# A change to a kernel

A Trainium2 kernel in raw Bass. Each change is traced through the code before it is run; then its result is given, and at the end why.

## The inputs

The reference program's inputs, by name, type and shape:

~~~text
x: float32 [4096, 128]
adj: float32 [4096, 4096]
L0_gnn_kernel: float32 [128, 128]
L0_gnn_bias: float32 [128]
L0_gnn_beta: float32 [4096]
L0_ffn_Wr: float32 [128, 64]
L0_ffn_br: float32 [64]
L0_ffn_W1: float32 [64, 128, 256]
L0_ffn_b1: float32 [64, 256]
L0_ffn_W2: float32 [64, 256, 128]
L0_ffn_b2: float32 [64, 128]
~~~

## The kernel

This version passes the check below. Parts that the changes do not touch are left out, as marked.

~~~python
from contextlib import ExitStack
import numpy as np
import concourse.bass as bass
from concourse import mybir
ALU = mybir.AluOpType
ACT = mybir.ActivationFunctionType
AX_X = mybir.AxisListType.X
F32 = mybir.dt.float32
F32R = mybir.dt.float32r
BF16 = mybir.dt.bfloat16
I32 = mybir.dt.int32
U32 = mybir.dt.uint32
P = 128
N = 4096
D = 128
H = 256
E = 64
K = 2
EPS = 1e-5
HC = H // P
TILES = N // P
GT = 4
NT = 2 * GT
GN = GT * P
GROUPS = N // GN
CJ = 4
CHUNKS = TILES // CJ
ROW = D + 4
ANSWER = D
PAD_DMAS = 8
PAD_RUN = 8
PAD_BLOCKS = P // PAD_RUN // PAD_DMAS
PADS = ((0, 0, 1, 0, 1, 0, 0, 1), (0, 1, 0, 1, 1, 1, 1, 0))
EXPERT_ROWS = N
NO_ANSWER = 1 << 20
SKIP = 1 << 21
B1_COL = H + HC * D
B2_COL = B1_COL + HC
WCOLS = B2_COL + 1
QUAD = 4
SLOTS = 8
SP_SLOTS = 4
BUFS, DEEP = 2, 4
EARLY = 2 * SLOTS
REST_CAP = N * K // P + E
OCTETS = (EARLY + REST_CAP) // SLOTS
SPLIT = 7
FIRST_SPLITS = (5, 6)
PARTS = 3
RING = 5
BATCHES = ((4, 4), (8, 4), (12, 8), (20, 8), (28, 4), (0, 4))
X_BEFORE = (1, 3, 4, 6)
OUT_CH = 4
OUT_STEPS = TILES // OUT_CH
def batch_of(j):
    return next(b for b, (first, count) in enumerate(BATCHES) if first <= j < first + count)
def half_made(b):
    return sum(count // 2 for _, count in BATCHES[:b])
def dve_half(b):
    first, count = BATCHES[b]
    return range(first, first + count // 2)
def act_half(b):
    first, count = BATCHES[b]
    return range(first + count // 2, first + count)
def z_made(j):
    b = batch_of(j)
    if j in dve_half(b):
        return "dve", half_made(b) + j - dve_half(b)[0] + 1
    return "act", half_made(b) + j - act_half(b)[0] + 1
def chunk_order(g):
    return [k for k in range(CHUNKS) if k != g] + [g]
def chunk_no(g, k):
    return g * CHUNKS + k
def is_split(g, k):
    return k < SPLIT if g > 0 else k in FIRST_SPLITS
def split_no(g, k):
    return len(FIRST_SPLITS) + (g - 1) * SPLIT + k if g > 0 else FIRST_SPLITS.index(k)
def chunk_of_split(m):
    if m < len(FIRST_SPLITS):
        return chunk_no(0, FIRST_SPLITS[m])
    m -= len(FIRST_SPLITS)
    return chunk_no(m // SPLIT + 1, m % SPLIT)
def slot_of(g, k):
    return chunk_no(g, k) % RING
def landed(g, k):
    return 16 * (chunk_no(g, k) // RING + 1)
def all_scattered(g):
    return (g // 2 + 1) * GT * K * 16
def lone_wait(eng, semaphore, value, passed):
    eng.wait_ge(semaphore, value)
    eng.sem_inc(passed, 1)
class Steps:
    def __init__(self, eng, sem):
        self.eng, self.sem, self.n = eng, sem, 0
    def after(self, instruction):
        instruction.then_inc(self.sem, 1)
        self.n += 1
        self.eng.wait_ge(self.sem, self.n)
def program(nc, x, adj_t, gnn_w, gnn_b, beta, wr, br, w_pack, out):
    rows = nc.dram_tensor("dispatched_rows", [E * EXPERT_ROWS, ROW], F32).ap()
    y_tok = nc.dram_tensor("expert_answers", [N * K, D], F32).ap()
    with ExitStack() as ctx:
        def sb(name, shape, dt=F32):
            return ctx.enter_context(nc.sbuf_tensor(name, shape, dt))
        def sem(name):
            return ctx.enter_context(nc.semaphore(name))
        def psum(name, cols):
            return ctx.enter_context(nc.psum_tensor(name, [P, cols], F32))
# ... lines 109 to 117 left out
        wrow_ps = spare_bank
        early_ps = spare_bank
        xt_ps = [rank_bank, spare_bank]
        up_ps = agg_ps
# ... lines 122 to 132 left out
        gnn_b_sb = sb("gnn_b_sb", [P, D])
        wr_sb = sb("wr_sb", [P, E])
        br_sb = sb("br_sb", [P, E])
        beta_sb = sb("beta_sb", [P, TILES])
        ident = sb("ident", [P, P])
        last_row = sb("last_row", [P, P])
        before = sb("before", [P, P], BF16)
        ones_b = sb("ones_b", [P, P], BF16)
        ones_f = sb("ones_f", [P, P])
        iota_e = sb("iota_e", [P, E])
        iota_back = sb("iota_back", [P, 1])
        iota_part = sb("iota_part", [P, 1])
        answer_tab = sb("answer_tab", [P, TILES, K])
        eps_sb = sb("eps_sb", [P, 1])
        pad_rows = sb("pad_rows", [P, PAD_RUN * ROW])
        stats = sb("stats", [P, NT, 6])
        mv = sb("mv", [P, NT, 2])
        stats0 = sb("stats0", [P, 2, NT, 6])
        mv0 = sb("mv0", [P, TILES, 2])
# ... lines 152 to 175 left out
        spare = sb("spare", [P, E])
# ... lines 177 to 182 left out
        own_spare = sb("own_spare", [P, E])
        in_use, expert, first, latest, wanted, taken_row, start_row, again = (
            sb(name, [P, 1])[:] for name in ("in_use", "expert", "first", "latest", "wanted", "taken_row", "start_row", "again"))
# ... lines 186 to 192 left out
        handled = sb("handled", [P, E])
        own_handled = sb("own_handled", [P, E])
        held = sb("held", [P, 1])[:]
        base = sb("base", [P, 1])[:]
# ... lines 197 to 199 left out
        def in_ring(cols, pattern, **sizes):
            nonlocal taken
            taken += cols
            assert taken <= RING * CJ * GN
            return ring[:, taken - cols:taken].rearrange(pattern, **sizes)
        w_sb = in_ring(SLOTS * WCOLS, "p (s c) -> p s c", s=SLOTS)
# ... lines 206 to 248 left out
        rank_done = sem("rank_done")
        diff_ready = sem("diff_ready")
        ex_ready = sem("ex_ready")
        slots_ready = sem("slots_ready")
        scattered = [sem(f"scattered{b}") for b in range(2)]
        early_total_done = sem("early_total_done")
        early_list_ready = sem("early_list_ready")
        early_list_turned = sem("early_list_turned")
        early_table_ready = sem("early_table_ready")
        total_done = sem("total_done")
        list_ready = sem("list_ready")
        list_turned = sem("list_turned")
        table_ready = sem("table_ready")
        skip_ready = sem("skip_ready")
        tile_in = [sem(f"tile_in{s}") for s in range(SLOTS)]
        x_turned = sem("x_turned")
        xt_ready = sem("xt_ready")
        up_done = sem("up_done")
        h_ready = sem("h_ready")
# ... lines 268 to 275 left out
        def quads_in_use(eng):
            return eng.value_load(table[1:2, 0:1], min_val=REST_CAP // 2 // QUAD, max_val=(EARLY + REST_CAP) // QUAD)
        def load_starts(engine, starts, first, tiles):
            return nc.values_load_multi_w_load_instructions(
                starts[0:1, bass.ds(first, tiles)], engines=[engine], min_val=0, max_val=E * EXPERT_ROWS - P)[1]
        def wait_scattered_before_last(eng):
            eng.wait_ge(scattered[GROUPS % 2], all_scattered(GROUPS - 2))
            eng.wait_ge(scattered[(GROUPS - 1) % 2], all_scattered(GROUPS - 3))
        def wait_all_scattered(eng):
            eng.wait_ge(scattered[GROUPS % 2], all_scattered(GROUPS - 2))
            eng.wait_ge(scattered[(GROUPS - 1) % 2], all_scattered(GROUPS - 1))
        def load_weights(eng, start, s):
            eng.dma_start(w_sb[:, s], w_pack[bass.ds(start // EXPERT_ROWS, 1)].rearrange("a p c -> (a p) c")).then_inc(tile_in[s], 16)
        def load_rows(eng, start, s):
            eng.dma_start(xin[:, s], rows[bass.ds(start, P), :]).then_inc(tile_in[s], 16)
        def load_tile(eng, start, s):
            load_weights(eng, start, s)
            load_rows(eng, start, s)
        def ahead(eng, turn, half, quads, steps):
            start, end = half * QUAD, half * QUAD + QUAD
            alike = end - max(distance for distance, _ in steps)
            def run(tiles, with_next):
                for s in tiles:
                    for distance, step in steps:
                        n = s + distance
                        if n < end or with_next:
                            if n < SLOTS:
                                step(turn, n)
                            else:
                                step(turn + 1, n - SLOTS)
# ... lines 306 to 313 left out
        SP, ACTIVATION = mybir.EngineType.SP, mybir.EngineType.Activation
        def group(g):
            return slice(g * GT, g * GT + GT)
        block = ctx.enter_context(nc.Block())
        @block.sync
        def _(sp):
            x_tiles = x.rearrange("(p t) f -> p t f", p=P)
            def load_x(b):
                first, count = BATCHES[b]
                sp.dma_start(x_sb[:, first:first + count], x_tiles[:, first:first + count]).then_inc(x_in[b], 16)
            load_x(0)
            def load_chunk(g, k):
                before_n = chunk_no(g, k) - RING
                if before_n >= 0:
                    before_g, before_k = before_n // CHUNKS, before_n % CHUNKS
                    if is_split(before_g, before_k):
                        sp.wait_ge(lo_ready, split_no(before_g, before_k) + 1)
                    else:
                        sp.wait_ge(chunk_used, before_n + 1)
                s = slot_of(g, k)
                sp.dma_start(adj_sb[:, s], adj_t[g, chunk_order(g)[k]]).then_inc(adj_in[s], 16)
            for k in range(CHUNKS):
                load_chunk(0, k)
# ... lines 337 to 339 left out
                if k == 1:
                    sp.wait_ge(bias_zero, 1)
                    sp.dma_start(gnn_w_sb[:], gnn_w).then_inc(params_in, 16)
                    sp.dma_start(beta_sb[:], beta).then_inc(params_in, 16)
                    sp.dma_start(gnn_b_sb[P - 1:P, :], gnn_b.partition_broadcast(1)).then_inc(params_in, 16)
                    sp.dma_start(wr_sb[:], wr).then_inc(params_in, 16)
                    sp.dma_start(br_sb[:], br.partition_broadcast(P)).then_inc(params_in, 16)
            sp.wait_ge(consts, 1)
            blocks = rows.rearrange("(e s r) c -> e s (r c)", e=E, r=PAD_RUN)
            padded = 0
            for g in range(1, GROUPS):
                for k in range(CHUNKS):
                    load_chunk(g, k)
                    for _ in range(PADS[g - 1][k] if g <= len(PADS) else 0):
                        start = padded // PAD_BLOCKS % 2 * E
                        sp.dma_start(blocks[:, padded:padded + PAD_BLOCKS],
                                     pad_rows[start:start + E, None, :].to_broadcast([E, PAD_BLOCKS, PAD_RUN * ROW])).then_inc(prefilled, 16)
                        padded += PAD_BLOCKS
            assert padded == P // PAD_RUN
            def next_tile(start, turn, s):
                sp.wait_ge(down_done, turn * SLOTS + (s + 1 + DEEP))
                load_tile(sp, start, s)
            sp.wait_ge(early_table_ready, 1)
            starts = load_starts(SP, early_table, 0, SP_SLOTS)
            for s in range(SP_SLOTS):
                load_weights(sp, starts[s], s)
            wait_scattered_before_last(sp)
            for s in range(SP_SLOTS):
                load_rows(sp, starts[s], s)
            starts = load_starts(SP, early_table, SLOTS, SP_SLOTS)
            for s in range(SP_SLOTS):
                next_tile(starts[s], 0, s)
            sp.wait_ge(table_ready, 1)
            quads = quads_in_use(sp)
            wait_all_scattered(sp)
            with sp.Fori(1, OCTETS - 1) as turn:
                with sp.If(turn * 2 + 2 < quads):
                    starts = load_starts(SP, table, turn * SLOTS + (SLOTS - EARLY), SP_SLOTS)
                    for s in range(QUAD):
                        next_tile(starts[s], turn, s)
                    with sp.If(turn * 2 + 3 < quads):
                        for s in range(QUAD, SP_SLOTS):
                            next_tile(starts[s], turn, s)
            for s in range(SLOTS):
                sp.wait_ge(y_out[s], ((quads + (1 if s < QUAD else 0)) // 2) * 16)
            answers = y_tok.rearrange("(p t k) f -> p t k f", p=P, k=K)
            for c in range(OUT_STEPS):
                sp.dma_start(y_in[:, c * OUT_CH:(c + 1) * OUT_CH], answers[:, c * OUT_CH:(c + 1) * OUT_CH]).then_inc(y_back[c], 16)
            for c in range(OUT_STEPS):
                sp.wait_ge(o_ready, c + 1)
                sp.dma_start(out.rearrange("(p t) f -> p t f", p=P)[:, c * OUT_CH:(c + 1) * OUT_CH],
                             x_sb[:, c * OUT_CH:(c + 1) * OUT_CH]).then_inc(stored, 16)
            sp.wait_ge(stored, 16 * OUT_STEPS)
        @block.gpsimd
        def _(pool):
# ... lines 395 to 398 left out
            pool.memset(gnn_b_sb[:], 0.0).then_inc(bias_zero, 1)
            pool.memset(ident[:], 0.0)
            pool.memset(last_row[:], 0.0)
            pool.memset(before[:], 0.0)
            pool.memset(ones_f[:], 1.0)
            pool.memset(seen[:], 0.0)
            own.after(pool.memset(payload[:, :, :, :, ANSWER + 1:ROW], 0.0))
            pool.affine_select(out=ident[:], in_=ident[:], compare_op=ALU.not_equal, fill=1.0, base=0,
                               pattern=[[-1, P]], channel_multiplier=1)
            pool.affine_select(out=last_row[:], in_=last_row[:], compare_op=ALU.not_equal, fill=1.0, base=1 - P,
                               pattern=[[0, P]], channel_multiplier=1)
            pool.affine_select(out=before[:], in_=before[:], compare_op=ALU.is_ge, fill=1.0, base=0,
                               pattern=[[-1, P]], channel_multiplier=1)
            pool.iota(iota_e[:], [[1, E]], base=0, channel_multiplier=0, allow_small_or_imprecise_dtypes=True)
            pool.iota(iota_back[:], [[0, 1]], base=-P, channel_multiplier=1, allow_small_or_imprecise_dtypes=True)
            pool.iota(iota_part[:], [[0, 1]], base=0, channel_multiplier=1, allow_small_or_imprecise_dtypes=True)
            pool.iota(answer_tab[:], [[K, TILES], [1, K]], base=0, channel_multiplier=TILES * K,
                      allow_small_or_imprecise_dtypes=True)
            own.after(pool.memset(pad_rows[:], 0.0))
            pool.memset(pad_rows[:].rearrange("p (r c) -> p r c", r=PAD_RUN)[:, :, ANSWER:ANSWER + 1], float(NO_ANSWER))
            own.after(pool.tensor_copy(gnn_wd[:, D:D + 1], last_row[:, 0:1]))
            pool.sem_inc(consts, 1)
            def low_z(b):
                first, count = BATCHES[b]
                pool.wait_ge(z_hi_ready, b + 1)
                for t in range(first, first + count, GT):
                    quad = slice(t, t + GT)
                    pool.tensor_tensor(z_lo[:, quad, :], z_sb[:, quad, :], z_hi[:, quad, :].bitcast(F32),
                                       ALU.subtract).then_inc(z_lo_ready, 1)
            for b in range(len(BATCHES)):
                low_z(b)
            def dispatch(g):
# ... lines 431 to 444 left out
                for t in range(GT):
                    for k in range(K):
                        pool.indirect_dma_start(rows, bass.IndirectOffsetOnAxis(ap=slot[:, b, t, k:k + 1], axis=0),
                                                payload[:, b, t, k, :], None).then_inc(scattered[b], 16)
            for g in range(GROUPS):
                dispatch(g)
            pool.wait_ge(table_ready, 1)
            quads = quads_in_use(pool)
            with pool.Fori(0, OCTETS) as turn:
                for half in range(2):
                    with pool.If(turn * 2 + half < quads):
                        for s in range(half * QUAD, half * QUAD + QUAD):
                            lone_wait(pool, y_ready, turn * SLOTS + (s + 1 + DEEP), passed)
                            pool.indirect_dma_start(y_tok, bass.IndirectOffsetOnAxis(ap=ans[:, s:s + 1], axis=0),
                                                    y_sb[:, s, :], None, bounds_check=N * K - 1,
                                                    oob_is_err=False).then_inc(y_out[s], 16)
        @block.scalar
        def _(act):
# ... lines 463 to 465 left out
            def root_z(b):
                first, count = BATCHES[b]
                act.wait_ge(var0, b + 1)
                nc.scalar.activation(root0[:, first:first + count], mv0[:, first:first + count, 1], ACT.Sqrt,
                                     bias=eps_sb[:]).then_inc(std0, 1)
            def make_z(b):
                act.wait_ge(shift0, b + 1)
                for t in act_half(b):
                    nc.scalar.activation(z_sb[:, t, 0:D - 1], x_sb[:, t, 0:D - 1], ACT.Identity,
                                         bias=shift0_sb[:, t:t + 1], scale=rstd0[:, t:t + 1]).then_inc(z_by_act, 1)
            def high_z(b):
                first, count = BATCHES[b]
                act.wait_ge(z_by_act, half_made(b + 1))
                act.wait_ge(z_by_dve, half_made(b + 1))
                nc.scalar.copy(z_hi[:, first:first + count, :], z_sb[:, first:first + count, :]).then_inc(z_hi_ready, 1)
            root_z(0)
            for b in range(len(BATCHES)):
# ... lines 483 to 486 left out
            def round_chunk(g, k):
                if g == GROUPS:
                    return
                act.wait_ge(adj_in[slot_of(g, k)], landed(g, k))
                m = split_no(g, k)
                if m >= PARTS:
                    act.wait_ge(chunk_used, chunk_of_split(m - PARTS) + 1)
                nc.scalar.copy(high[:, m % PARTS], adj_sb[:, slot_of(g, k)]).then_inc(hi_ready, 1)
            def copy_agg(g):
                act.wait_ge(chunk_used, (g + 1) * CHUNKS)
                nc.scalar.copy(agg_sb[:], agg_ps[g % 2][:]).then_inc(agg_copied, 1)
            def root(g):
                act.wait_ge(var1, g + 1)
                nc.scalar.activation(std[:, 0:GT], mv[:, 0:GT, 1], ACT.Sqrt, bias=eps_sb[:]).then_inc(std1, 1)
            def normalise(g):
                act.wait_ge(shift_ready, g + 1)
                if g >= 2:
                    act.wait_ge(scattered[g % 2], all_scattered(g - 2))
                for t in range(GT):
                    last = nc.scalar.activation(payload[:, g % 2, t, :, 0:D],
                                                x_sb[:, g * GT + t:g * GT + t + 1, :].to_broadcast([P, K, D]), ACT.Identity,
                                                bias=shift[:, t:t + 1], scale=rstd[:, t:t + 1])
                last.then_inc(z1_ready, 1)
            def copy_z1t(g):
                act.wait_ge(z1_turned, g + 1)
                nc.scalar.copy(z1t[:], turn_ps[:]).then_inc(z1t_ready, 1)
            for k in FIRST_SPLITS:
                round_chunk(0, k)
            for k in range(PARTS):
                round_chunk(1, k)
            for g in range(1, GROUPS):
                copy_agg(g - 1)
                round_chunk(g, 3)
                root(g - 1)
                round_chunk(g, 4)
                normalise(g - 1)
                round_chunk(g, 5)
                copy_z1t(g - 1)
                round_chunk(g, 6)
                for k in range(PARTS):
                    round_chunk(g + 1, k)
            copy_agg(GROUPS - 1)
            root(GROUPS - 1)
            normalise(GROUPS - 1)
            copy_z1t(GROUPS - 1)
            act.wait_ge(early_list_turned, 1)
            nc.scalar.copy(early_table[:], early_ps[0:1, E:E + EARLY]).then_inc(early_table_ready, 1)
            act.wait_ge(early_table_ready, 1)
            starts = load_starts(ACTIVATION, early_table, SP_SLOTS, SLOTS - SP_SLOTS)
            for s in range(SP_SLOTS, SLOTS):
                load_weights(act, starts[s - SP_SLOTS], s)
            wait_scattered_before_last(act)
            for s in range(SP_SLOTS, SLOTS):
                load_rows(act, starts[s - SP_SLOTS], s)
            act.wait_ge(diff_ready, 1)
            nc.scalar.activation(ex[:], diff[:], ACT.Exp).then_inc(ex_ready, 1)
            act.sem_inc(y_ready, DEEP)
            def copy_y(turn, s):
                act.wait_ge(down_done, turn * SLOTS + (s + 1 + DEEP))
                nc.scalar.copy(y_sb[:, s, :], down_ps[s % DEEP][:, 0:D]).then_inc(y_ready, 1)
            starts = load_starts(ACTIVATION, early_table, SLOTS + SP_SLOTS, SLOTS - SP_SLOTS)
            for s in range(SLOTS):
                copy_y(0, s)
                if s >= SP_SLOTS:
                    load_tile(act, starts[s - SP_SLOTS], s)
            act.wait_ge(table_ready, 1)
            quads = quads_in_use(act)
            wait_all_scattered(act)
            def copy_octet(turn):
                for half in range(2):
                    with act.If(turn * 2 + half < quads):
                        for s in range(half * QUAD, half * QUAD + QUAD):
                            copy_y(turn, s)
            with act.Fori(1, OCTETS - 1) as turn:
                with act.If(turn * 2 + 3 < quads):
                    starts = load_starts(ACTIVATION, table, turn * SLOTS + (SLOTS + SP_SLOTS - EARLY), SLOTS - SP_SLOTS)
                    for s in range(SLOTS):
                        copy_y(turn, s)
# ... lines 565 to 576 left out
        def _(dve):
            own = Steps(dve, dve_own)
            v = nc.vector
            def spread_x(b):
                first, count = BATCHES[b]
                dve.wait_ge(x_in[b], 16)
                for t in range(count):
                    last = v.bn_stats(stats0[:, b % 2, t, :], x_sb[:, first + t, :])
                own.after(last)
                for t in range(count):
                    last = v.bn_aggr(mv0[:, first + t, :], stats0[:, b % 2, t, :])
                last.then_inc(var0, 1)
            def make_z(b):
                first, count = BATCHES[b]
                tiles = slice(first, first + count)
                dve.wait_ge(std0, b + 1)
                own.after(v.reciprocal(rstd0[:, tiles], root0[:, tiles]))
                v.scalar_tensor_tensor(out=shift0_sb[:, tiles], in0=mv0[:, tiles, 0], scalar=-1.0, in1=rstd0[:, tiles],
                                       op0=ALU.mult, op1=ALU.mult).then_inc(shift0, 1)
                for t in dve_half(b):
                    v.tensor_scalar(z_sb[:, t, 0:D - 1], x_sb[:, t, 0:D - 1], mv0[:, t, 0:1], rstd0[:, t:t + 1],
                                    ALU.subtract, ALU.mult).then_inc(z_by_dve, 1)
            spread_x(0)
            for b in range(len(BATCHES)):
# ... lines 601 to 603 left out
            def low_part(g, k):
                if g == GROUPS:
                    return
                m = split_no(g, k)
                dve.wait_ge(hi_ready, m + 1)
                v.tensor_tensor(low[:, m % PARTS], adj_sb[:, slot_of(g, k)], high[:, m % PARTS].bitcast(F32),
                                ALU.subtract).then_inc(lo_ready, 1)
            def residual(g):
                dve.wait_ge(gnn_done, g + 1)
# ... lines 613 to 624 left out
            def shifts(g):
                dve.wait_ge(std1, g + 1)
                own.after(v.reciprocal(rstd[:, 0:GT], std[:, 0:GT]))
                v.scalar_tensor_tensor(out=shift[:], in0=mv[:, 0:GT, 0], scalar=-1.0, in1=rstd[:, 0:GT],
                                       op0=ALU.mult, op1=ALU.mult).then_inc(shift_ready, 1)
            def add_diag(g):
                k = CHUNKS - 1
                dve.wait_ge(adj_in[slot_of(g, k)], landed(g, k))
                for t in range(GT):
                    own_rows = adj_sb[:, slot_of(g, k), t, t * P:(t + 1) * P]
                    v.scalar_tensor_tensor(out=own_rows, in0=ident[:], scalar=beta_sb[:, g * GT + t:g * GT + t + 1], in1=own_rows,
                                           op0=ALU.mult, op1=ALU.add).then_inc(diag_added, 1)
            def choose(g):
                dve.wait_ge(logits_done, g + 1)
                own.after(v.tensor_tensor(logits[:], logit_ps, br_sb[:, None, :].to_broadcast([P, GT, E]), ALU.add))
                for t in range(GT):
                    last = v.max(top[:, g * GT + t, :], logits[:, t, :])
                own.after(last)
                for t in range(GT):
                    last = v.max_index(top_i[:, t, :], top[:, g * GT + t, :], logits[:, t, :])
                own.after(last)
                own.after(v.tensor_tensor(hot[:], iota_e[:, None, None, :].to_broadcast([P, GT, K, E]),
                                          top_i[:, :, 0:K].to_broadcast([P, GT, K, E]), ALU.is_equal))
                if g > 1:
                    dve.wait_ge(seen_ready, g - 1)
                v.tensor_tensor(mask[:, g % 2], hot[:, :, 0, :], hot[:, :, 1, :], ALU.add).then_inc(mask_ready, 1)
            def place(g):
                dve.wait_ge(rank_done, g + 1)
                for k in range(K):
                    last = v.tensor_tensor(work[:, :, k, :], hot[:, :, k, :], rank_ps, ALU.mult)
                own.after(last)
                own.after(v.tensor_reduce(rank[:], work[:], AX_X, ALU.add))
                v.scalar_tensor_tensor(out=slot[:, g % 2], in0=top_i[:, :, 0:K], scalar=float(EXPERT_ROWS),
                                       in1=rank[:], op0=ALU.mult, op1=ALU.add).then_inc(slots_ready, 1)
            dve.wait_ge(consts, 1)
            dve.wait_ge(wrow_done, 1)
            own.after(v.tensor_tensor(gnn_wd[:, 0:D], gnn_w_sb[:], wrow_ps[:, 0:D], ALU.subtract))
            v.tensor_tensor(gnn_wd[:, 0:D], gnn_wd[:, 0:D], gnn_b_sb[:], ALU.add).then_inc(wd_ready, 1)
            for k in FIRST_SPLITS:
# ... lines 664 to 667 left out
            for g in range(1, GROUPS):
                residual(g - 1)
                low_part(g, 3)
                shifts(g - 1)
                low_part(g, 4)
                low_part(g, 5)
                low_part(g, 6)
                add_diag(g)
                choose(g - 1)
                low_part(g + 1, 0)
                place(g - 1)
                low_part(g + 1, 1)
                low_part(g + 1, 2)
            residual(GROUPS - 1)
            shifts(GROUPS - 1)
            dve.wait_ge(early_total_done, 1)
            own.after(v.tensor_copy(cnt_i[:], early_ps[:, 0:E]))
            own.after(v.tensor_scalar(tiles_i[:], cnt_i[:], 7, None, ALU.logical_shift_right))
            own.after(v.tensor_copy(tiles_f[:], tiles_i[:]))
            own.after(v.tensor_tensor_scan(upto[:], tiles_f[:], ones_f[:, 0:E], 0.0, ALU.add, ALU.mult))
            own.after(v.tensor_scalar(capped[:], upto[:], float(EARLY), None, ALU.min))
            early_total = capped[:, E - 1:E]
            v.tensor_copy(handled[:, 0:1], capped[:, 0:1])
            v.tensor_tensor(handled[:, 1:E], capped[:, 1:E], capped[:, 0:E - 1], ALU.subtract)
            v.tensor_scalar(skip_tab[:, 0:EARLY], iota_e[:, 0:EARLY], early_total, float(SKIP), ALU.is_ge, ALU.mult)
            v.tensor_scalar(past[:], capped[:], iota_part[:], None, ALU.is_le)
            v.tensor_tensor(in_use, iota_part[:], early_total, ALU.is_lt)
            own.after(v.scalar_tensor_tensor(out=lw[:], in0=capped[:], scalar=iota_part[:], in1=capped[:], op0=ALU.is_le, op1=ALU.mult))
            v.tensor_reduce(expert, past[:], AX_X, ALU.add)
            own.after(v.tensor_reduce(first, lw[:], AX_X, ALU.max))
            own.after(v.tensor_scalar(wanted, iota_part[:], first, float(P), ALU.subtract, ALU.mult))
            own.after(v.scalar_tensor_tensor(out=start_row, in0=expert, scalar=float(EXPERT_ROWS), in1=wanted,
                                             op0=ALU.mult, op1=ALU.add))
            v.tensor_copy(early_lst[:, 1:2], in_use)
            v.tensor_tensor(early_lst[:, 0:1], start_row, in_use, ALU.mult).then_inc(early_list_ready, 1)
            choose(GROUPS - 1)
            place(GROUPS - 1)
            v.tensor_tensor(diff[:], top[:, :, 1], top[:, :, 0], ALU.subtract).then_inc(diff_ready, 1)
            dve.wait_ge(total_done, 1)
            v.tensor_scalar(spare[:], last_ps[:, 0:E], float(-P), 0.0, ALU.add, ALU.max)
            own.after(v.tensor_scalar(cnt_i[:], last_ps[:, 0:E], float(P - 1), None, ALU.add))
            own.after(v.tensor_scalar(tiles_i[:], cnt_i[:], 7, None, ALU.logical_shift_right))
            own.after(v.tensor_copy(tiles_f[:], tiles_i[:]))
            own.after(v.tensor_tensor(tiles_f[:], tiles_f[:], handled[:], ALU.subtract))
            own.after(v.tensor_tensor_scan(upto[:], tiles_f[:], ones_f[:, 0:E], 0.0, ALU.add, ALU.mult))
            total = upto[:, E - 1:E]
            v.tensor_scalar(past[:], upto[:], iota_part[:], None, ALU.is_le)
            v.scalar_tensor_tensor(out=lw[:], in0=upto[:], scalar=iota_part[:], in1=upto[:], op0=ALU.is_le, op1=ALU.mult)
            v.tensor_tensor(in_use, iota_part[:], total, ALU.is_lt)
            own.after(v.tensor_scalar(q_i[:, 0:1], total, float(EARLY + QUAD - 1), None, ALU.add))
            v.tensor_scalar(q_i[:, 1:2], q_i[:, 0:1], 2, None, ALU.logical_shift_right)
            own.after(v.tensor_reduce(expert, past[:], AX_X, ALU.add))
            v.tensor_reduce(first, lw[:], AX_X, ALU.max)
            v.scalar_tensor_tensor(out=own_handled[:], in0=iota_e[:], scalar=expert, in1=handled[:], op0=ALU.is_equal, op1=ALU.mult)
            own.after(v.scalar_tensor_tensor(out=own_spare[:], in0=iota_e[:], scalar=expert, in1=spare[:], op0=ALU.is_equal, op1=ALU.mult))
            v.tensor_reduce(latest, own_spare[:], AX_X, ALU.add)
            own.after(v.tensor_reduce(held, own_handled[:], AX_X, ALU.add))
            own.after(v.tensor_tensor(base, first, held, ALU.subtract))
            own.after(v.tensor_scalar(wanted, iota_part[:], base, float(P), ALU.subtract, ALU.mult))
            own.after(v.tensor_tensor(taken_row, wanted, latest, ALU.min))
            own.after(v.scalar_tensor_tensor(out=start_row, in0=expert, scalar=float(EXPERT_ROWS), in1=taken_row,
                                             op0=ALU.mult, op1=ALU.add))
            v.tensor_tensor(lst[:, 0:1], start_row, in_use, ALU.mult)
            v.tensor_copy(lst[:, 1:2], q_i[:, 1:2])
            own.after(v.tensor_tensor(again, wanted, taken_row, ALU.subtract))
            own.after(v.tensor_scalar(again, again, float(-P), in_use, ALU.add, ALU.mult))
            own.after(v.tensor_scalar(again_diag[:], ident[:], again, None, ALU.mult))
            dve.sem_inc(list_ready, 1)
            dve.wait_ge(list_turned, 1)
            v.tensor_copy(table[:], last_ps[0:2, 0:P]).then_inc(table_ready, 1)
            v.tensor_scalar(skip_tab[:, EARLY:EARLY + P], last_ps[:, P:2 * P], iota_back[:], float(SKIP), ALU.is_gt, ALU.mult).then_inc(skip_ready, 1)
            dve.wait_ge(ex_ready, 1)
            own.after(v.tensor_scalar(den[:], ex[:], 1.0, None, ALU.add))
            own.after(v.reciprocal(den[:], den[:]))
            v.tensor_copy(gates[:, :, 0], den[:])
            own.after(v.tensor_tensor(gates[:, :, 1], ex[:], den[:], ALU.mult))
            dve.sem_inc(gates_done, 1)
            dve.wait_ge(skip_ready, 1)
            dve.sem_inc(xt_ready, BUFS)
            dve.sem_inc(h_ready, BUFS)
            quads = quads_in_use(dve)
            def copy_xt(turn, s):
                dve.wait_ge(x_turned, turn * SLOTS + (s + 1 + BUFS))
                dve.wait_ge(up_done, turn * SLOTS + (s + 1))
                v.tensor_copy(xt_sb[:, s % 2, :], xt_ps[s % 2][:, 0:P]).then_inc(xt_ready, 1)
            def relu(turn, s):
                if not isinstance(turn, int) or turn > 0:
                    dve.wait_ge(y_out[s], turn * 16)
                v.tensor_tensor(ans[:, s:s + 1], xin[:, s, ANSWER:ANSWER + 1],
                                skip_tab[:, bass.ds(turn * SLOTS + s, 1)], ALU.add)
                dve.wait_ge(up_done, turn * SLOTS + (s + 1 + BUFS))
                dve.wait_ge(down_done, turn * SLOTS + (s + 1))
                for c in range(HC):
                    last = v.tensor_scalar(h_sb[:, s % DEEP, c, :], up_ps[s % 2][:, c * P:(c + 1) * P],
                                           w_sb[:, s, B1_COL + c:B1_COL + c + 1], 0.0, ALU.add, ALU.max)
                last.then_inc(h_ready, 1)
            steps = [(1, relu), (3, copy_xt)]
# ... lines 765 to 767 left out
            copy_xt(0, 2)
            for half in range(2):
                ahead(dve, 0, half, None, steps)
            with dve.Fori(1, OCTETS) as turn:
                for half in range(2):
                    with dve.If(turn * 2 + half < quads):
                        ahead(dve, turn, half, quads, steps)
            for c in range(OUT_STEPS):
                tiles = range(c * OUT_CH, (c + 1) * OUT_CH)
# ... lines 777 to 785 left out
        def _(pe):
            mm = nc.tensor.matmul
            def warm(products, where):
                for _ in range(products):
                    mm(where[:, 0:512], ones_b[:], ones_b[:, None, :].to_broadcast([P, GT, P]), start=True, stop=True)
# ... lines 791 to 793 left out
            def gnn(g):
                if g > 0:
                    pe.wait_ge(var1, g)
                pe.wait_ge(wd_ready, 1)
                pe.wait_ge(agg_copied, g + 1)
                for t in range(GT):
                    last = mm(gnn_ps[:, t // 2, t % 2, :], agg_sb[:, t * P:(t + 1) * P], gnn_wd[:], start=True, stop=True)
                last.then_inc(gnn_done, 1)
            def turn_z1(g):
                pe.wait_ge(z1_ready, g + 1)
                for t in range(GT):
                    last = nc.tensor.transpose(turn_ps[:, t * P:(t + 1) * P], payload[:, g % 2, t, 0, 0:D], ident[:])
                last.then_inc(z1_turned, 1)
            def router(g):
                pe.wait_ge(z1t_ready, g + 1)
                for t in range(GT):
                    last = mm(logit_ps[:, t, :], z1t[:, t * P:(t + 1) * P], wr_sb[:], start=True, stop=True)
                last.then_inc(logits_done, 1)
            def ranks(g):
                pe.wait_ge(mask_ready, g + 1)
                if g > 0:
                    pe.wait_ge(seen_ready, g)
                mm(rank_ps, before[:], mask[:, g % 2], start=True, stop=False)
                mm(rank_ps, ones_b[:], seen[:, None, :].to_broadcast([P, GT, E]), start=False, stop=False)
                for t in range(1, GT):
                    last = mm(rank_ps[:, t:GT, :], ones_b[:], mask[:, g % 2, t - 1:t, :].to_broadcast([P, GT - t, E]),
                              start=False, stop=(t == GT - 1))
                last.then_inc(rank_done, 1)
            def whole_chunk(g, k, step):
                pe.wait_ge(adj_in[slot_of(g, k)], landed(g, k))
                if k == CHUNKS - 1:
                    pe.wait_ge(diag_added, (g + 1) * GT)
                for u in range(CJ):
                    j = chunk_order(g)[k] * CJ + u
                    step(k * CJ + u, j)
                    last = mm(agg_ps[g % 2][:], z_sb[:, j, :], adj_sb[:, slot_of(g, k), u, :],
                              start=(k + u == 0), stop=(k + 1 == CHUNKS and u + 1 == CJ))
                last.then_inc(chunk_used, 1)
            def split_chunk(g, k, step):
                m = split_no(g, k)
                pe.wait_ge(hi_ready, m + 1)
                first = chunk_order(g)[k] * CJ
                for u in range(CJ):
                    step(k * CJ + u, first + u)
                    mm(agg_ps[g % 2][:], z_hi[:, first + u, :], high[:, m % PARTS, u, :], start=(k + u == 0), stop=False)
                    mm(agg_ps[g % 2][:], z_lo[:, first + u, :], high[:, m % PARTS, u, :], start=False, stop=False)
                pe.wait_ge(lo_ready, m + 1)
                for u in range(CJ):
                    last = mm(agg_ps[g % 2][:], z_hi[:, first + u, :], low[:, m % PARTS, u, :], start=False, stop=False)
                last.then_inc(chunk_used, 1)
            def no_step(_, j):
                pass
            def z_here(_, j):
                maker, made = z_made(j)
                pe.wait_ge(z_by_dve if maker == "dve" else z_by_act, made)
            for k in range(CHUNKS):
# ... lines 850 to 854 left out
                if k == CHUNKS // 2:
                    pe.wait_ge(consts, 1)
                    pe.wait_ge(params_in, 16 * 5)
                    mm(wrow_ps[:, 0:D], last_row[:], gnn_w_sb[:], start=True, stop=True).then_inc(wrow_done, 1)
            pe.wait_ge(z_lo_ready, TILES // GT)
            for g in range(1, GROUPS):
                def step(j, _):
                    if j == 2:
                        gnn(g - 1)
                    if j == 16:
                        turn_z1(g - 1)
                    if j == 20:
                        router(g - 1)
                    if j == 28:
                        ranks(g - 1)
                for k in range(CHUNKS):
                    (split_chunk if is_split(g, k) else whole_chunk)(g, k, step)
            pe.wait_ge(seen_ready, GROUPS - 1)
            mm(early_ps[:, 0:E], ones_b[:], seen[:], start=True, stop=True).then_inc(early_total_done, 1)
            gnn(GROUPS - 1)
            turn_z1(GROUPS - 1)
            router(GROUPS - 1)
            pe.wait_ge(early_list_ready, 1)
            nc.tensor.transpose(early_ps[0:2, E:E + P], early_lst[:], ident[:]).then_inc(early_list_turned, 1)
            ranks(GROUPS - 1)
            pe.wait_ge(seen_ready, GROUPS)
            mm(last_ps[:, 0:E], ones_b[:], seen[:], start=True, stop=True).then_inc(total_done, 1)
            warm(13, turn_ps)
            pe.wait_ge(list_ready, 1)
            nc.tensor.transpose(last_ps[0:2, 0:P], lst[:], ident[:])
            mm(last_ps[:, P:2 * P], ones_f[:], again_diag[:], start=True, stop=True).then_inc(list_turned, 1)
            warm(12, turn_ps)
            pe.wait_ge(table_ready, 1)
            pe.wait_ge(skip_ready, 1)
            pe.sem_inc(x_turned, BUFS)
            pe.sem_inc(up_done, BUFS)
            pe.sem_inc(down_done, DEEP)
            quads = quads_in_use(pe)
            def turn_x(turn, s):
                pe.wait_ge(tile_in[s], turn * 32 + 32)
                pe.wait_ge(xt_ready, turn * SLOTS + (s + 1))
                nc.tensor.transpose(xt_ps[s % 2][:, 0:P], xin[:, s, 0:D], ident[:]).then_inc(x_turned, 1)
            def up(turn, s):
                pe.wait_ge(xt_ready, turn * SLOTS + (s + 1 + BUFS))
                pe.wait_ge(h_ready, turn * SLOTS + (s + 1))
                for c in range(HC):
                    last = mm(up_ps[s % 2][:, c * P:(c + 1) * P], w_sb[:, s, c * P:(c + 1) * P], xt_sb[:, s % 2, :],
                              start=True, stop=True)
                last.then_inc(up_done, 1)
            def down(turn, s):
                pe.wait_ge(y_ready, turn * SLOTS + (s + 1))
                y = down_ps[s % DEEP][:, 0:D]
                mm(y, w_sb[:, s, B2_COL:B2_COL + 1].to_broadcast([P, P]), ident[:], start=True, stop=False)
                pe.wait_ge(h_ready, turn * SLOTS + (s + 1 + BUFS))
                for c in range(HC):
                    last = mm(y, h_sb[:, s % DEEP, c, :], w_sb[:, s, H + c * D:H + (c + 1) * D],
                              start=False, stop=(c == HC - 1))
                last.then_inc(down_done, 1)
            turn_x(0, 0)
            turn_x(0, 1)
            up(0, 0)
            turn_x(0, 2)
            up(0, 1)
            with pe.Fori(0, OCTETS) as turn:
                for half in range(2):
                    with pe.If(turn * 2 + half < quads):
                        ahead(pe, turn, half, quads, [(3, turn_x), (0, down), (2, up)])
def kernel(x, adj, L0_gnn_kernel, L0_gnn_bias, L0_gnn_beta, L0_ffn_Wr, L0_ffn_br, L0_ffn_W1, L0_ffn_b1, L0_ffn_W2, L0_ffn_b2):
    import concourse.bacc as bacc
    from concourse.bass_utils import run_bass_kernel_spmd
    a = np.asarray
    adj_t = a(adj).reshape(P, GROUPS, GT, P, CHUNKS, CJ).transpose(1, 4, 3, 5, 2, 0).reshape(GROUPS, CHUNKS, P, CJ, GN)
    w1 = a(L0_ffn_W1)
    w2 = a(L0_ffn_W2).reshape(E, HC, P, D).transpose(0, 2, 1, 3).reshape(E, P, HC * D)
    b1 = a(L0_ffn_b1).reshape(E, HC, P).transpose(0, 2, 1)
    b2 = a(L0_ffn_b2).reshape(E, P, 1)
    arrays = {
        "x": a(x), "adj_t": adj_t, "gnn_w": a(L0_gnn_kernel), "gnn_b": a(L0_gnn_bias),
        "beta": a(L0_gnn_beta).reshape(P, TILES), "wr": a(L0_ffn_Wr), "br": a(L0_ffn_br),
        "w_pack": np.concatenate([w1, w2, b1, b2], axis=2),
    }
    arrays = {name: np.ascontiguousarray(v) for name, v in arrays.items()}
    nc = bacc.Bacc("TRN2", target_bir_lowering=False, num_devices=1)
    args = [nc.dram_tensor(name, v.shape, mybir.dt.from_np(v.dtype), kind="ExternalInput").ap() for name, v in arrays.items()]
    out = nc.dram_tensor("out", [N, D], F32, kind="ExternalOutput").ap()
    program(nc, *args, out)
    result = run_bass_kernel_spmd(nc, [arrays], core_ids=[0])
    return result.results[0]["out"]
~~~

## The check

Each version is built for the chip and then run in the instruction-level simulator with its race detector on. The run must end, and the outputs must be finite and agree with the reference within bounds. A version can fail by a data race, a semaphore race, a deadlock, NaN or inf, wrong values, a read of memory that it has not written, or a refusal by the build. The simulator fills memory that was never written with NaN and refuses most reads of bytes that still belong to an earlier tile.

## Change 1, to the kernel above

~~~diff
--- before.py
+++ after.py
@@ -35,8 +35,8 @@
 NO_ANSWER = 1 << 20
 SKIP = 1 << 21
 B1_COL = H + HC * D
-B2_COL = B1_COL + HC
-WCOLS = B2_COL + 1
+WCOLS = B1_COL + HC
+AHEAD = 2
 QUAD = 4
 SLOTS = 8
 SP_SLOTS = 4
@@ -96,7 +96,7 @@
         instruction.then_inc(self.sem, 1)
         self.n += 1
         self.eng.wait_ge(self.sem, self.n)
-def program(nc, x, adj_t, gnn_w, gnn_b, beta, wr, br, w_pack, out):
+def program(nc, x, adj_t, gnn_w, gnn_b, beta, wr, br, w_pack, b2, out):
     rows = nc.dram_tensor("dispatched_rows", [E * EXPERT_ROWS, ROW], F32).ap()
     y_tok = nc.dram_tensor("expert_answers", [N * K, D], F32).ap()
     with ExitStack() as ctx:
@@ -139,7 +139,13 @@
         before = sb("before", [P, P], BF16)
         ones_b = sb("ones_b", [P, P], BF16)
         ones_f = sb("ones_f", [P, P])
-        iota_e = sb("iota_e", [P, E])
+        iota_twice = sb("iota_twice", [P, 2, E])
+        iota_e = iota_twice[:, 0, :]
+        b2_in = sb("b2_in", [P, D])
+        b2_parts = sb("b2_parts", [P, D], F32R)
+        own_expert = sb("own_expert", [P, 2, E])
+        chosen = sb("chosen", [P, EARLY + P + AHEAD])
+        of_tile = sb("of_tile", [P, SLOTS], F32R)
         iota_back = sb("iota_back", [P, 1])
         iota_part = sb("iota_part", [P, 1])
         answer_tab = sb("answer_tab", [P, TILES, K])
@@ -255,6 +261,15 @@
         early_list_ready = sem("early_list_ready")
         early_list_turned = sem("early_list_turned")
         early_table_ready = sem("early_table_ready")
+        b2_landed = sem("b2_landed")
+        b2_high_ready = sem("b2_high_ready")
+        b2_ready = sem("b2_ready")
+        early_chosen_turned = sem("early_chosen_turned")
+        chosen_turned = sem("chosen_turned")
+        chosen_ready = sem("chosen_ready")
+        chosen_copied = sem("chosen_copied")
+        own_expert_ready = sem("own_expert_ready")
+        rest_chosen_ready = sem("rest_chosen_ready")
         total_done = sem("total_done")
         list_ready = sem("list_ready")
         list_turned = sem("list_turned")
@@ -355,6 +370,9 @@
                         sp.dma_start(blocks[:, padded:padded + PAD_BLOCKS],
                                      pad_rows[start:start + E, None, :].to_broadcast([E, PAD_BLOCKS, PAD_RUN * ROW])).then_inc(prefilled, 16)
                         padded += PAD_BLOCKS
+                if g == 2:
+                    for half in range(2):
+                        sp.dma_start(b2_in[half * E:(half + 1) * E, :], b2).then_inc(b2_landed, 16)
             assert padded == P // PAD_RUN
             def next_tile(start, turn, s):
                 sp.wait_ge(down_done, turn * SLOTS + (s + 1 + DEEP))
@@ -409,8 +427,9 @@
                                pattern=[[0, P]], channel_multiplier=1)
             pool.affine_select(out=before[:], in_=before[:], compare_op=ALU.is_ge, fill=1.0, base=0,
                                pattern=[[-1, P]], channel_multiplier=1)
-            pool.iota(iota_e[:], [[1, E]], base=0, channel_multiplier=0, allow_small_or_imprecise_dtypes=True)
+            pool.iota(iota_twice[:], [[0, 2], [1, E]], base=0, channel_multiplier=0, allow_small_or_imprecise_dtypes=True)
             pool.iota(iota_back[:], [[0, 1]], base=-P, channel_multiplier=1, allow_small_or_imprecise_dtypes=True)
+            pool.memset(chosen[:, EARLY + P:], 0.0)
             pool.iota(iota_part[:], [[0, 1]], base=0, channel_multiplier=1, allow_small_or_imprecise_dtypes=True)
             pool.iota(answer_tab[:], [[K, TILES], [1, K]], base=0, channel_multiplier=TILES * K,
                       allow_small_or_imprecise_dtypes=True)
@@ -523,6 +542,9 @@
                 round_chunk(g, 5)
                 copy_z1t(g - 1)
                 round_chunk(g, 6)
+                if g == 3:
+                    act.wait_ge(b2_landed, 2 * 16)
+                    nc.scalar.copy(b2_parts[:], b2_in[:]).then_inc(b2_high_ready, 1)
                 for k in range(PARTS):
                     round_chunk(g + 1, k)
             copy_agg(GROUPS - 1)
@@ -538,10 +560,18 @@
             wait_scattered_before_last(act)
             for s in range(SP_SLOTS, SLOTS):
                 load_rows(act, starts[s - SP_SLOTS], s)
+            act.wait_ge(early_chosen_turned, 1)
+            nc.scalar.copy(chosen[:, 0:EARLY], early_ps[:, E + P:E + P + EARLY]).then_inc(chosen_ready, 1)
             act.wait_ge(diff_ready, 1)
             nc.scalar.activation(ex[:], diff[:], ACT.Exp).then_inc(ex_ready, 1)
             act.sem_inc(y_ready, DEEP)
+            act.wait_ge(chosen_ready, 1)
+            for s in range(AHEAD):
+                nc.scalar.copy(of_tile[:, s:s + 1], chosen[:, s:s + 1]).then_inc(chosen_copied, 1)
+            def copy_chosen(tile, s):
+                nc.scalar.copy(of_tile[:, s:s + 1], chosen[:, bass.ds(tile, 1)]).then_inc(chosen_copied, 1)
             def copy_y(turn, s):
+                copy_chosen(turn * SLOTS + (s + AHEAD), (s + AHEAD) % SLOTS)
                 act.wait_ge(down_done, turn * SLOTS + (s + 1 + DEEP))
                 nc.scalar.copy(y_sb[:, s, :], down_ps[s % DEEP][:, 0:D]).then_inc(y_ready, 1)
             starts = load_starts(ACTIVATION, early_table, SLOTS + SP_SLOTS, SLOTS - SP_SLOTS)
@@ -550,6 +580,7 @@
                 if s >= SP_SLOTS:
                     load_tile(act, starts[s - SP_SLOTS], s)
             act.wait_ge(table_ready, 1)
+            act.wait_ge(rest_chosen_ready, 1)
             quads = quads_in_use(act)
             wait_all_scattered(act)
             def copy_octet(turn):
@@ -674,6 +705,9 @@
                 low_part(g, 6)
                 add_diag(g)
                 choose(g - 1)
+                if g == 4:
+                    dve.wait_ge(b2_high_ready, 1)
+                    v.tensor_tensor(b2_parts[E:P, :], b2_in[E:P, :], b2_parts[E:P, :].bitcast(F32), ALU.subtract).then_inc(b2_ready, 1)
                 low_part(g + 1, 0)
                 place(g - 1)
                 low_part(g + 1, 1)
@@ -695,6 +729,7 @@
             own.after(v.scalar_tensor_tensor(out=lw[:], in0=capped[:], scalar=iota_part[:], in1=capped[:], op0=ALU.is_le, op1=ALU.mult))
             v.tensor_reduce(expert, past[:], AX_X, ALU.add)
             own.after(v.tensor_reduce(first, lw[:], AX_X, ALU.max))
+            v.tensor_scalar(own_expert[:], iota_twice[:], expert, None, ALU.is_equal)
             own.after(v.tensor_scalar(wanted, iota_part[:], first, float(P), ALU.subtract, ALU.mult))
             own.after(v.scalar_tensor_tensor(out=start_row, in0=expert, scalar=float(EXPERT_ROWS), in1=wanted,
                                              op0=ALU.mult, op1=ALU.add))
@@ -718,8 +753,8 @@
             v.tensor_scalar(q_i[:, 1:2], q_i[:, 0:1], 2, None, ALU.logical_shift_right)
             own.after(v.tensor_reduce(expert, past[:], AX_X, ALU.add))
             v.tensor_reduce(first, lw[:], AX_X, ALU.max)
-            v.scalar_tensor_tensor(out=own_handled[:], in0=iota_e[:], scalar=expert, in1=handled[:], op0=ALU.is_equal, op1=ALU.mult)
-            own.after(v.scalar_tensor_tensor(out=own_spare[:], in0=iota_e[:], scalar=expert, in1=spare[:], op0=ALU.is_equal, op1=ALU.mult))
+            v.scalar_tensor_tensor(out=own_handled[:], in0=iota_e, scalar=expert, in1=handled[:], op0=ALU.is_equal, op1=ALU.mult)
+            own.after(v.scalar_tensor_tensor(out=own_spare[:], in0=iota_e, scalar=expert, in1=spare[:], op0=ALU.is_equal, op1=ALU.mult))
             v.tensor_reduce(latest, own_spare[:], AX_X, ALU.add)
             own.after(v.tensor_reduce(held, own_handled[:], AX_X, ALU.add))
             own.after(v.tensor_tensor(base, first, held, ALU.subtract))
@@ -733,6 +768,8 @@
             own.after(v.tensor_scalar(again, again, float(-P), in_use, ALU.add, ALU.mult))
             own.after(v.tensor_scalar(again_diag[:], ident[:], again, None, ALU.mult))
             dve.sem_inc(list_ready, 1)
+            dve.wait_ge(early_chosen_turned, 1)
+            v.tensor_scalar(own_expert[:], iota_twice[:], expert, None, ALU.is_equal).then_inc(own_expert_ready, 1)
             dve.wait_ge(list_turned, 1)
             v.tensor_copy(table[:], last_ps[0:2, 0:P]).then_inc(table_ready, 1)
             v.tensor_scalar(skip_tab[:, EARLY:EARLY + P], last_ps[:, P:2 * P], iota_back[:], float(SKIP), ALU.is_gt, ALU.mult).then_inc(skip_ready, 1)
@@ -742,6 +779,8 @@
             v.tensor_copy(gates[:, :, 0], den[:])
             own.after(v.tensor_tensor(gates[:, :, 1], ex[:], den[:], ALU.mult))
             dve.sem_inc(gates_done, 1)
+            dve.wait_ge(chosen_turned, 1)
+            v.tensor_copy(chosen[:, EARLY:EARLY + P], early_ps[:, 2 * P:3 * P]).then_inc(rest_chosen_ready, 1)
             dve.wait_ge(skip_ready, 1)
             dve.sem_inc(xt_ready, BUFS)
             dve.sem_inc(h_ready, BUFS)
@@ -876,6 +915,8 @@
             router(GROUPS - 1)
             pe.wait_ge(early_list_ready, 1)
             nc.tensor.transpose(early_ps[0:2, E:E + P], early_lst[:], ident[:]).then_inc(early_list_turned, 1)
+            pe.wait_ge(early_table_ready, 1)
+            nc.tensor.transpose(early_ps[:, E + P:E + 2 * P], own_expert[:], ident[:]).then_inc(early_chosen_turned, 1)
             ranks(GROUPS - 1)
             pe.wait_ge(seen_ready, GROUPS)
             mm(last_ps[:, 0:E], ones_b[:], seen[:], start=True, stop=True).then_inc(total_done, 1)
@@ -883,7 +924,12 @@
             pe.wait_ge(list_ready, 1)
             nc.tensor.transpose(last_ps[0:2, 0:P], lst[:], ident[:])
             mm(last_ps[:, P:2 * P], ones_f[:], again_diag[:], start=True, stop=True).then_inc(list_turned, 1)
+            pe.wait_ge(chosen_ready, 1)
+            pe.wait_ge(own_expert_ready, 1)
+            nc.tensor.transpose(early_ps[:, 2 * P:3 * P], own_expert[:], ident[:]).then_inc(chosen_turned, 1)
             warm(12, turn_ps)
+            pe.wait_ge(b2_ready, 1)
+            pe.wait_ge(rest_chosen_ready, 1)
             pe.wait_ge(table_ready, 1)
             pe.wait_ge(skip_ready, 1)
             pe.sem_inc(x_turned, BUFS)
@@ -904,7 +950,8 @@
             def down(turn, s):
                 pe.wait_ge(y_ready, turn * SLOTS + (s + 1))
                 y = down_ps[s % DEEP][:, 0:D]
-                mm(y, w_sb[:, s, B2_COL:B2_COL + 1].to_broadcast([P, P]), ident[:], start=True, stop=False)
+                pe.wait_ge(chosen_copied, turn * SLOTS + (s + 1))
+                mm(y, of_tile[:, s:s + 1].to_broadcast([P, P]), b2_parts[:], start=True, stop=False)
                 pe.wait_ge(h_ready, turn * SLOTS + (s + 1 + BUFS))
                 for c in range(HC):
                     last = mm(y, h_sb[:, s % DEEP, c, :], w_sb[:, s, H + c * D:H + (c + 1) * D],
@@ -927,11 +974,10 @@
     w1 = a(L0_ffn_W1)
     w2 = a(L0_ffn_W2).reshape(E, HC, P, D).transpose(0, 2, 1, 3).reshape(E, P, HC * D)
     b1 = a(L0_ffn_b1).reshape(E, HC, P).transpose(0, 2, 1)
-    b2 = a(L0_ffn_b2).reshape(E, P, 1)
     arrays = {
         "x": a(x), "adj_t": adj_t, "gnn_w": a(L0_gnn_kernel), "gnn_b": a(L0_gnn_bias),
         "beta": a(L0_gnn_beta).reshape(P, TILES), "wr": a(L0_ffn_Wr), "br": a(L0_ffn_br),
-        "w_pack": np.concatenate([w1, w2, b1, b2], axis=2),
+        "w_pack": np.concatenate([w1, w2, b1], axis=2), "b2": a(L0_ffn_b2),
     }
     arrays = {name: np.ascontiguousarray(v) for name, v in arrays.items()}
     nc = bacc.Bacc("TRN2", target_bir_lowering=False, num_devices=1)
~~~

### Trace

1. The diff, hunk by hunk.
- Constants: `B2_COL` goes; `WCOLS` = 512 + 2 = 514 (was 515); `AHEAD = 2`.
- `program` takes `b2`, shape [64, 128].
- SBUF: `iota_twice` [128,2,64], `iota_e` becomes a view of it; `b2_in`, `b2_parts` (F32R), `own_expert` [128,2,64], `chosen` [128,146], `of_tile` [128,8] (F32R).
- Nine new semaphores.
- SP: two DMAs of `b2` into the halves of `b2_in` at g == 2.
- Pool: iota over `iota_twice`; memset of `chosen[:, 144:146]`.
- ACT: copy `b2_in` to `b2_parts` at g == 3; copy `early_ps[:, 192:208]` to `chosen[:, 0:16]`; two first `of_tile` copies; `copy_chosen` inside `copy_y`; wait on `rest_chosen_ready` after `table_ready`.
- DVE: low part of `b2_parts[64:128]` at g == 4; two writes of `own_expert`; `iota_e` operands; copy `early_ps[:, 256:384]` to `chosen[:, 16:144]`.
- PE: two transposes into `early_ps` (`spare_bank`); waits on `b2_ready`, `rest_chosen_ready`; bias matmul from `of_tile` and `b2_parts`.
- Host: `b2` passed separately.

2. Does the bias come out right? Partitions 0-63 of `b2_parts` hold the rounded b2, and 64-127 hold `b2_in` minus the rounded value. `own_expert[p, h, e]` is 1 where `expert[p] == e`. Its transpose puts tile p's one-hot in column p, at rows e and 64+e. The matmul sums high plus low of that expert into every output row. The early columns 192:208 are tiles 0-15 and the rest are tiles 16-143, so the indices agree.

3. The b2 chain: `b2_landed` reaches 32 and ACT waits for the full `2 * 16`. `b2_high_ready` orders the DVE subtraction, and `b2_ready` orders PE before any `down`. Can the g == 3 wait hang? SP issues these DMAs after the chunks of g = 2, which need only progress that ACT has made before that point. Both DVE inputs start at partition 64, the same quadrant. The F32R write and `bitcast(F32)` read mirror `low_part`. A broadcast F32R stationary operand is new, and the Trainium skill does not say whether the builder accepts it, so it stays open.

4. First write of `own_expert`. It reads `expert` after `own.after(... first ...)`, whose wait follows the `expert` reduce on an in-order queue. `own.after(wanted)` follows the write, and `early_list_ready` comes later still. PE waits `early_list_ready`, so the transpose reads finished data. The second write waits `early_chosen_turned`, which closes the write-after-read. Does the first write's read of `expert` precede the later rewrite of `expert`? Many `own.after` waits lie between them.

5. Collisions on `spare_bank`, in order:
- DVE reads `early_ps[:, 0:E]` with `own.after`, before `early_list_ready`.
- ACT reads `[0:1, 64:80]`, then increments `early_table_ready`, which PE waits on before the first new transpose.
- ACT reads 192:208 after `early_chosen_turned`. PE's second transpose waits `chosen_ready`.
- DVE reads 256:384 after `chosen_turned`. PE waits `rest_chosen_ready` before `turn_x(0, 1)` writes `xt_ps[1]`, the same bank.

Whether `last_ps` or `turn_ps` alias this bank is in left-out lines. The printed accesses are all ordered.

6. Deadlock among the new waits? PE waits `chosen_ready`. ACT gives it after `wait_scattered_before_last`, which needs dispatches up to group 6, and `early_chosen_turned`, already issued by PE. PE waits `own_expert_ready`, which DVE gives just after `list_ready`. DVE waits `chosen_turned` after `ex_ready`, and ACT's `Exp` needs only `chosen_ready`'s predecessors and `diff_ready`. ACT's `copy_y(0, s)` waits on `down_done`. PE reaches `down` after `rest_chosen_ready`, which DVE gives without needing `copy_y`. No cycle forms.

7. Counting `chosen_copied`. The first two copies give 1 and 2. `copy_y` for tile n first copies tile n+2, which is increment n+3. `down` for tile n waits for n+1, which is the copy of tile n. For n = 0 it waits for 1; for n = 5 it waits for 6, given in `copy_y(0, 3)` ahead of that call's `down_done` wait. The last tile T-1 needs T, given by `copy_y` of T-3. One in-order engine makes all the increments. The largest index is 143 + 2 = 145, inside 146 columns, and Pool's memset before `consts` covers 144:146.

8. Reuse of an `of_tile` slot. The copy of tile n+2 overwrites the slot that `down(n-6)` read. The preceding `copy_y(n-1)` waited `down_done >= n + DEEP`, which means n tiles are done, including n-6. Closed.

9. Which columns of `chosen` does ACT read before `act.wait_ge(rest_chosen_ready, 1)`? The first copies read 0 and 1. `copy_y(0, s)` for s = 0..7 reads 2..9. All lie in 0:16, written by ACT itself and guarded by `act.wait_ge(chosen_ready, 1)`. The loop from turn 1 reads 10 upward, reaches column 16 at s = 6, and stands after the wait. The memset columns are ordered through `consts` to PE and on to ACT. The left-out ACT lines 565 to 576 follow that wait.

10. `iota_e` is now an access pattern of shape [128,64]. The unchanged uses `iota_e[:, None, None, :]` and `iota_e[:, 0:EARLY]` index an access pattern. The passing code slices such views, as in `rank_ps[:, t:GT, :]`, and the shape is unchanged.

11. The transpose operand. `own_expert[:]` is three-dimensional, [128, 2, 64], and contiguous, 128 elements per partition. The output `early_ps[:, 192:320]` is [128,128]. Every earlier transpose passes a two-dimensional input. The data amounts match, and the hardware reads a contiguous run of 128. Whether the builder demands a two-dimensional operand is not shown, and the Trainium skill does not say. This remains a build risk.

12. `copy_chosen` reads `chosen[:, bass.ds(tile, 1)]` with a register offset on ACT inside the loop. The offset is element-aligned and on an SBUF source. The destination is static. DVE writes 16:144 and the turn-0 reads touch only 2..9, so they are disjoint. The dynamic reads come after `rest_chosen_ready`.

13. The removed bias matmul carried no wait. `w_sb` shrinks by 8 columns in the ring, which moves later views down, but they stay disjoint. SBUF grows by roughly 2.4 KiB per partition; the total cannot be formed from the printed lines.

14. Weighing. No fault follows from the printed lines: each new read has a writer ordered by a semaphore, the counts agree, and the bank accesses alternate. The open risks are builder acceptance of the three-dimensional transpose input and of the broadcast F32R operand. The riskiest access is the second transpose into `spare_bank` against ACT's read, closed by `pe.wait_ge(chosen_ready, 1)`, with the later DVE read closed by `pe.wait_ge(rest_chosen_ready, 1)`. The forecast is a pass, with a build refusal as the likeliest alternative.

Verdict before the run: it passes the check (chance of passing: 60 in 100).

### Result

The version passed the check. It also gave the right result on a Trainium2 chip.

## Why change 1 passed

A near version failed with a data race:

~~~text
PsumBankConflict: PSUM bank conflict (core 0): PE WRITE(bank7) and the earlier DVE READ(bank7) both use PSUM bank 7, partitions 0-31, and nothing orders them: the earlier instruction is DVE instruction #471 and engine PE is only synchronized with DVE instructions through #470.
Prior Instruction I-2584 : DVE TensorCopy wait:S[chosen_turned]>=1 out=[dt.float32@chosen_set+16:[[146, 128], [1, 128]]] in=[dt.float32@bank7_set+256:[[512, 128], [1, 128]]]  update:S[rest_chosen_ready]++1
[cut]
~~~

From that version to this one:

~~~diff
--- before.py
+++ after.py
@@ -930,4 +930,5 @@
             warm(12, turn_ps)
             pe.wait_ge(b2_ready, 1)
+            pe.wait_ge(rest_chosen_ready, 1)
             pe.wait_ge(table_ready, 1)
             pe.wait_ge(skip_ready, 1)
~~~

The easiest place to break is the bank behind `early_ps = spare_bank`, which is also `xt_ps[1]` through `xt_ps = [rank_bank, spare_bank]`. The change adds a late DVE read of it, `v.tensor_copy(chosen[:, EARLY:EARLY + P], early_ps[:, 2 * P:3 * P])`, issued after `table_ready` and `skip_ready` have been incremented. In the earlier kernel the last read of `early_ps` was ACT's `early_table` copy; the two old waits cannot cover a later DVE instruction.

The near version lacks `pe.wait_ge(rest_chosen_ready, 1)`. Its message names that copy (I-2584, wait on `chosen_turned`, input `bank7_set+256`, update of `rest_chosen_ready`) and says PE is synchronized with DVE only through #470, while the copy is #471. The PE write is cut; it is likely `turn_x(0, 1)`. Its `xt_ready` wait for 2 is met by `dve.sem_inc(xt_ready, BUFS)`, a bare increment that follows the copy in program order without marking its completion.

The columns, 0:128 against 256:384, are disjoint. The deciding rule is in the Trainium skill, "PSUM — Partial Sum Buffer": two engines on one bank and quadrant collide even at different addresses, and an increment attached to the engine instruction fires on its completion, while one on a trailing sequencer instruction can fire earlier. The message agrees. The added wait is on the copy's own `then_inc` and precedes every `turn_x`. The near version on a chip: not run.

The trace in hindsight. Step 5 decided it: it tied DVE's read of 256:384 to `turn_x(0, 1)` writing `xt_ps[1]` and closed it with the wait on `rest_chosen_ready`.

Step 14 ranked the ACT read under `chosen_ready` as riskiest and this place second; a version without that wait is not run. The result settles the doubts of steps 3, 11 and 13: the broadcast F32R stationary operand and the three-dimensional transpose input build, SBUF has room, and a chip gave right values. Steps 5, 6 and 9 rested on left-out lines (bank aliases, `dispatch`, ACT's loop tail); step 10 cited `rank_ps`, whose definition is not printed.

To carry over. When a change adds a late read of a PSUM bank that another name aliases, find PE's next write under every alias and check that PE waits on an increment that shows that read complete, such as one attached to the read itself. Waits on earlier instructions, a bare `sem_inc` after the read with no drain or wait for the read's completion between, and disjoint columns do not order it.
